# A change to a kernel

A Trainium2 kernel in raw Bass. Each change is traced through the code before it is run; then its result is given, and at the end why.

## The inputs

From the reference program:

~~~python
kernel_name = 'mk_pixart_seq_d1_seqx_r4_915f68'
~~~

The reference program's inputs, by name, type and shape:

~~~text
x: float32 [4, 512, 256]
cond_1024: float32 [4, 256]
ctx_768: float32 [4, 512, 192]
L0_xcond_ln1_w: float32 [256]
L0_xcond_ln1_b: float32 [256]
L0_xcond_g1_w: float32 [256, 256]
L0_xcond_g1_b: float32 [256]
L0_xcond_b1_w: float32 [256, 256]
L0_xcond_b1_b: float32 [256]
L0_xcond_ln2_w: float32 [256]
L0_xcond_ln2_b: float32 [256]
L0_xcond_g2_w: float32 [256, 256]
L0_xcond_g2_b: float32 [256]
L0_xcond_b2_w: float32 [256, 256]
L0_xcond_b2_b: float32 [256]
L0_xcond_sa_wq: float32 [256, 1024]
L0_xcond_sa_wkv: float32 [256, 2048]
L0_xcond_sa_wo: float32 [1024, 256]
L0_xcond_sa_bo: float32 [256]
L0_xcond_ca_lnc_w: float32 [192]
L0_xcond_ca_lnc_b: float32 [192]
L0_xcond_ca_wq: float32 [256, 1024]
L0_xcond_ca_wkv: float32 [192, 2048]
L0_xcond_ca_wo: float32 [1024, 256]
L0_xcond_ca_bo: float32 [256]
L0_xcond_ff_w1: float32 [256, 1024]
L0_xcond_ff_b1: float32 [1024]
L0_xcond_ff_w2: float32 [1024, 256]
L0_xcond_ff_b2: float32 [256]
~~~

## The kernel

This version passes the check below. Parts that the changes do not touch are left out, as marked.

~~~python
import concourse.bass as bass
from concourse import mybir
from contextlib import ExitStack
F32 = mybir.dt.float32
F32R = mybir.dt.float32r
I32 = mybir.dt.int32
ALU = mybir.AluOpType
ACT = mybir.ActivationFunctionType
AX = mybir.AxisListType
NB = 4
N = 512
TT = N // 128
D = 256
KT = D // 128
DC = 192
CK = DC // KT
DH = 64
H = 16
NP = H // 2
FF = 4 * D
FT = FF // 128
EPS = 1e-5
NEWTON = 3
RSQRT_GUESS = float(0x5F3759DF)
QKV = 3 * 128
WQKV = KT * QKV
WPACK = WQKV + D
T_BLOCKS = 2 * TT
S_TILES = 2 * TT
X_ROUNDS = 4
AHEAD = TT
RING = (("S", 4), ("T", 0), ("S", 5), ("S", 6), ("S", 7), ("T", 1), ("T", 2), ("T", 3),
        ("T", 4), ("T", 5), ("S", 8), ("T", 6), ("S", 9), ("T", 7), ("S", 10), ("S", 11))
CROSS = NP
def build(nc, x_d, ctx_d, pack_d, cond_d, ada_d, cols_d, ctxln_d, rows_d, w1_d, w2_d, rope_d, out_d):
    stack = ExitStack()
    with stack:
        attention_only = ExitStack()
        def sb(name, shape, dt=F32, where=stack):
            return where.enter_context(nc.sbuf_tensor(name, shape, dt))
        def sem(name):
            return stack.enter_context(nc.semaphore(name))
# ... lines 43 to 46 left out
        zero = sb("zero", [128, 1])
# ... lines 48 to 60 left out
        y = sb("y", [128, N])
        def asb(name, shape, dt=F32):
            return sb(name, shape, dt, attention_only)
        ctx_hi = asb("ctx_hi", [128, NB, KT, N], F32R)
        ctx_lo = asb("ctx_lo", [128, NB, KT, N], F32R)
        ctx_in = asb("ctx_rows", [128, NB, TT, DC])
        ctx_ln = asb("ctx_ln", [CK, 2, KT])
        ada_w = asb("ada_w", [128, 4, KT, D])
        rope = asb("rope", [128, 2, TT, 4, DH])
        w_raw = asb("w_raw", [128, WPACK])
        w_hi = asb("w_hi", [128, WQKV], F32R)
        w_lo = asb("w_lo", [128, WQKV], F32R)
# ... lines 73 to 77 left out
        q_hi = asb("q_hi", [128, 2, 2, N], F32R)
        q_lo = asb("q_lo", [128, 2, 2, N], F32R)
        k_parts = asb("k_parts", [128, 2, 2, N], F32R)
        v = asb("v", [128, 2, TT, 128])
        probs = asb("probs", [128, S_TILES, N])
        probs_t = asb("probs_t", [128, T_BLOCKS, N])
        neg_max = asb("neg_max", [128, 2, S_TILES])
# ... lines 85 to 98 left out
        ps = stack.enter_context(nc.psum_tensor("ps", [128, 8, N], F32))
        def ring_ps(kind, n):
            return ps[:, RING.index((kind, n if kind == "T" or n >= AHEAD else n + S_TILES)) % 4, :]
        av_ps = ps[:, 4, :]
        proj_ps = (ps[:, 5, :], ps[:, 7, :])
# ... lines 104 to 110 left out
        ctx_loaded = sem("ctx_loaded")
# ... lines 112 to 119 left out
        ln_split = sem("ln_split")
        biased = sem("biased")
        w_loaded = sem("w_loaded")
        w_step = sem("w_step")
        w_split = sem("w_split")
        wo_step = sem("wo_step")
        wo_split = sem("wo_split")
        projected = sem("projected")
        roped = sem("roped")
        v_ready = sem("v_ready")
        rot_ready = sem("rot_ready")
        qk_turned = sem("qk_turned")
        qk_high = sem("qk_high")
        qk_low = sem("qk_low")
        scored = sem("scored")
        maxed = sem("maxed")
# ... lines 136 to 143 left out
        o_projected = sem("o_projected")
        o_added = sem("o_added")
# ... lines 146 to 155 left out
        X, C = 0, 1
# ... lines 157 to 162 left out
        place = {}
        for n, (kind, b, ada) in enumerate(order):
            place[(kind, b, len([1 for o in order[:n] if o[0] == kind and o[1] == b]))] = n
        def norms(phase, s):
            which = (after_self, after_cross)[phase].get(s, [])
            return [place[(kind, b, (phase + 1) if kind == X else 0)] for kind, b in which]
        def x_norms_before(n):
            return sum(1 for kind, _, _ in order[:n] if kind == X)
        UNITS = 4 * 2 * NP
        X_READ = 3 * TT + 2 + 3 * NEWTON
        def run_slots(eng, slot, norm):
            done = NB
            for phase in range(2):
                first = phase * NP
                with eng.Fori(first, first + NP - 1) as w:
                    for b in range(NB):
                        slot(w * 4 + b, b, w, phase, phase, [], done)
                w = first + NP - 1
                for b in range(NB):
                    after = phase if b < NB - 1 else phase + 1
                    lns = norms(phase, b)
                    slot(4 * w + b, b, w, phase, after if after < 2 else None, lns, done)
                    done += len(lns)
                for n in norms(phase, NB):
                    norm(n)
                    done += 1
        def source(n):
            kind, b, _ = order[n]
            return (x[:, b, :, :], 128) if kind == X else (ctx_in[:, b, :, :], CK)
        ADA_STEPS = 4 * 2 * KT
        block = stack.enter_context(nc.Block())
        @block.sync
        def _(sp):
            sp.dma_start(x[:, 0, :, :], x_d[0].rearrange("(t p) d -> p t d", p=128)).then_inc(x_in[0], 16)
            sp.dma_start(w_raw[:, :], pack_d[0]).then_inc(w_loaded, 16)
            for b in range(1, NB):
                sp.dma_start(x[:, b, :, :], x_d[b].rearrange("(t p) d -> p t d", p=128)).then_inc(x_in[b], 16)
            for b in range(NB):
                sp.dma_start(ctx_in[:, b, :, :], ctx_d[b].rearrange("(t p) d -> p t d", p=128))\
                  .then_inc(ctx_loaded, 16)
            with sp.Fori(1, 2 * NP) as w:
                sp.wait_ge(wo_split, w)
                sp.dma_start(w_raw[:, :], pack_d[bass.ds(w, 1), :, :].rearrange("a p c -> p (a c)"))\
                  .then_inc(w_loaded, 16)
            sp.wait_ge(ln_split, 2 * place[(C, NB - 1, 0)] + 2)
            sp.dma_start(w1_raw[:, :, :], w1_d).then_inc(ffw_loaded, 16)
            sp.dma_start(w2_raw[:, :, :], w2_d).then_inc(ffw_loaded, 16)
            with sp.Fori(0, NB) as b:
                sp.wait_ge(y_added, b + 1)
                sp.dma_start(out_d[bass.ds(b, 1), :, :].rearrange("a (t p) d -> p (a t) d", p=128),
                             x[:, bass.ds(b, 1), :, :].rearrange("p a t d -> p (a t) d")).then_inc(stored, 16)
            sp.wait_ge(stored, 16 * NB)
        @block.gpsimd
        def _(pool):
            pool.memset(ident[:, :], 0.0).then_inc(ident_ready, 1)
            pool.memset(zero[:, :], 0.0).then_inc(zero_ready, 1)
            pool.wait_ge(ident_ready, 1)
            pool.affine_select(out=ident[:, :], in_=ident[:, :], compare_op=ALU.not_equal, fill=1.0,
                               base=0, pattern=[[-1, 128]], channel_multiplier=1).then_inc(ident_ready, 1)
            def split_w(w):
                pool.wait_ge(w_loaded, 16 * w + 16)
                raw = w_raw[:, 0:WQKV]
                pool.tensor_tensor(w_hi[:, :], raw, zero[:, :].broadcast_to([128, WQKV]), ALU.add).then_inc(w_step, 1)
                pool.wait_ge(w_step, w + 1)
                pool.tensor_tensor(w_lo[:, :], raw, w_hi[:, :], ALU.subtract).then_inc(w_split, 1)
            def split_wo(w):
                raw = w_raw[:, WQKV:WPACK]
                pool.tensor_tensor(wo_hi[:, :], raw, zero[:, :].broadcast_to([128, D]), ALU.add).then_inc(wo_step, 1)
                pool.wait_ge(wo_step, w + 1)
                pool.tensor_tensor(wo_lo[:, :], raw, wo_hi[:, :], ALU.subtract)\
                    .then_inc(wo_split, 1)
            def add_rotation(u, tt):
                pool.wait_ge(roped, 4 * u + tt + 1)
                a = rot_a[:, tt % 2, :, :].unsqueeze(2).broadcast_to([128, 4, 2, DH])
                c = rot_b[:, tt % 2, :, :].unsqueeze(2).broadcast_to([128, 4, 2, DH])
                pool.tensor_tensor(rotated[:, tt, :, :, :], a, c, ALU.add).then_inc(rot_ready, 1)
            def add_bias(n):
                kind, b, _ = order[n]
                if kind == X:
                    k = sum(1 for kind, _, _ in order[:n] if kind == X) // NB
                    pool.wait_ge(ln_step, X_READ * (n + 1))
                    pool.tensor_tensor(x[:, b, :, :], x[:, b, :, :],
                                       bias_rows[:, k, :].unsqueeze(1).broadcast_to([128, TT, D]),
                                       ALU.add).then_inc(biased, 1)
            pool.wait_ge(zero_ready, 1)
            split_w(0)
            for tt in range(TT):
                add_rotation(0, tt)
            pool.wait_ge(rows_in, 16)
            for n in range(NB):
                add_bias(n)
            def slot(u, b, w, phase, after, lns, done):
                if after is not None:
                    for tt in range(TT):
                        if tt == 0:
                            pool.wait_ge(qk_turned, 4 * u + 4)
                        add_rotation(u + 1, tt)
                        if tt == 0 and b == 0:
                            split_wo(w)
                if b == 2 and not (isinstance(w, int) and w == 2 * NP - 1):
                    pool.wait_ge(projected, 16 * w + 16)
                    split_w(w + 1)
                for n in lns:
                    add_bias(n)
            run_slots(pool, slot, add_bias)
        @block.scalar
        def _(act):
# ... lines 270 to 275 left out
            def norm(n):
                kind, b, ada = order[n]
                rows = source(n)[1]
                for r in range(KT):
                    act.wait_ge(ln_turned, 2 * n + r + 1)
                    if 2 * n + r > 0:
                        act.wait_ge(ln_split, 2 * n + r)
                    if kind == X:
                        scale, shift = ada_scale[:, ada, r, b:b + 1], ada_shift[:, ada, r, b:b + 1]
                    else:
                        scale, shift = ctx_ln[:, 0, r:r + 1], ctx_ln[:, 1, r:r + 1]
                    act.activation(y[0:rows, :], side_ps[0:rows, :], ACT.Identity, bias=shift, scale=scale)\
                       .then_inc(ln_scaled, 1)
            def keep_v(u, par, tt):
                act.wait_ge(projected, 4 * u + tt + 1)
                act.copy(v[:, par, tt, :], proj_ps[tt % 2][:, 2 * 128:QKV]).then_inc(v_ready, 1)
            def high(u, par, r):
                act.wait_ge(qk_turned, 4 * u + r + 1)
                dst = (k_parts if r % 2 else q_hi)[:, par, r // 2, :]
                act.copy(dst, side_ps).then_inc(qk_high, 1)
            def exp(u, par, i):
                act.wait_ge(maxed, 8 * u + i + 1)
                act.activation(probs[:, i, :], ring_ps("S", i), ACT.Exp, bias=neg_max[:, par, i:i + 1],
                               accum_out=row_sum[:, par, i:i + 1]).then_inc(exped, 1)
            def keep_turned(u, j):
                act.wait_ge(turned, 8 * u + j + 1)
                act.copy(probs_t[:, j, :], ring_ps("T", j)).then_inc(probs_t_ready, 1)
            act.wait_ge(cols_in, 32)
            act.wait_ge(ada_step, ADA_STEPS)
            norm(0)
            for tt in range(TT):
                keep_v(0, 0, tt)
            for r in range(X_ROUNDS):
                high(0, 0, r)
            for n in range(1, NB):
                norm(n)
            for i in range(AHEAD):
                exp(0, 0, i)
            def slot(u, b, w, phase, after, lns, done):
                par, nxt = b % 2, (b + 1) % 2
                v1 = (lambda tt: keep_v(u + 1, nxt, tt)) if after is not None else (lambda tt: None)
                hi1 = (lambda r: high(u + 1, nxt, r)) if after is not None else (lambda r: None)
                e1 = (lambda i: exp(u + 1, nxt, i)) if after is not None else (lambda i: None)
                v1(0)
                v1(1)
                exp(u, par, 4)
                keep_turned(u, 0)
                v1(2)
                exp(u, par, 5)
                v1(3)
                exp(u, par, 6)
                exp(u, par, 7)
                keep_turned(u, 1)
                keep_turned(u, 2)
                keep_turned(u, 3)
                hi1(0)
                keep_turned(u, 4)
                hi1(1)
                keep_turned(u, 5)
                e1(0)
                hi1(2)
                keep_turned(u, 6)
                e1(1)
                hi1(3)
                keep_turned(u, 7)
                e1(2)
                act.wait_ge(averaged, 4 * u + 4)
                act.copy(o_hi[:, :], av_ps).then_inc(o_high, 1)
                e1(3)
                for n in lns:
                    norm(n)
            run_slots(act, slot, norm)
            act.wait_ge(projected, 4 * UNITS)
            act.wait_ge(ffw_loaded, 32)
            act.copy(w1_hi[:, :, :], w1_raw[:, :, :]).then_inc(ffw_high, 1)
            act.copy(w2_hi[:, :, :], w2_raw[:, :, :]).then_inc(ffw_high, 1)
            with act.Fori(0, NB) as b:
                for f in range(FT):
# ... lines 354 to 359 left out
        def _(pe):
            pe.wait_ge(ada_in, 32)
            for m in range(4):
                for kt in range(KT):
                    for kc in range(KT):
                        mm = pe.matmul(proj_ps[1][:, (m * KT + kt) * NB:(m * KT + kt + 1) * NB],
                                       ada_w[:, m, kc, kt * 128:(kt + 1) * 128], cond[:, kc, :],
                                       start=(kc == 0), stop=(kc == KT - 1))
            mm.then_inc(ada_mm, 1)
            pe.wait_ge(ident_ready, 2)
            def parts(out, a_hi, a_lo, b_hi, b_lo, first=True, last=True):
                pe.matmul(out, a_hi, b_hi, start=first, stop=False)
                pe.matmul(out, a_hi, b_lo, start=False, stop=False)
                return pe.matmul(out, a_lo, b_hi, start=False, stop=last)
            def norm(n):
                rows = source(n)[1]
                pe.wait_ge(ln_step, X_READ * (n + 1))
                for r in range(KT):
                    if 2 * n + r > 0:
                        pe.wait_ge(ln_scaled, 2 * n + r)
                    for tt in range(TT):
                        mm = pe.transpose(side_ps[0:rows, tt * 128:(tt + 1) * 128],
                                          z[:, tt, r * rows:(r + 1) * rows], ident[:, :])
                    mm.then_inc(ln_turned, 1)
            def project(u, b, w, phase, tt, first=False):
                cut = slice(tt * 128, (tt + 1) * 128)
                if tt == 0:
                    pe.wait_ge(ln_split, 2 * place[(X, b, phase)] + 2)
                    pe.wait_ge(w_split, w + 1)
                if not (first and tt < 2):
                    pe.wait_ge(roped, 4 * u + tt - 1)
                out = proj_ps[tt % 2]
                if phase == 0:
                    for kt in range(KT):
                        c = slice(kt * QKV, (kt + 1) * QKV)
                        mm = parts(out[:, 0:QKV], xn_hi[:, b, kt, cut], xn_lo[:, b, kt, cut],
                                   w_hi[:, c], w_lo[:, c], kt == 0, kt == KT - 1)
                else:
                    if tt == 0:
                        pe.wait_ge(ln_split, 2 * place[(C, b, 0)] + 2)
                    for kt in range(KT):
                        c = slice(kt * 128, (kt + 1) * 128)
                        parts(out[:, 0:128], xn_hi[:, b, kt, cut], xn_lo[:, b, kt, cut],
                              w_hi[:, c], w_lo[:, c], kt == 0, kt == KT - 1)
                    for kt in range(KT):
                        c = slice(KT * 128 + kt * 256, KT * 128 + (kt + 1) * 256)
                        mm = parts(out[:, 128:QKV], ctx_hi[0:CK, b, kt, cut], ctx_lo[0:CK, b, kt, cut],
                                   w_hi[0:CK, c], w_lo[0:CK, c], kt == 0, kt == KT - 1)
                mm.then_inc(projected, 1)
            def turn_qk(u, r, done, first=False):
                if r == 0:
                    pe.wait_ge(rot_ready, 4 * u + 4)
                    pe.wait_ge(ln_scaled, 2 * done)
                if not (first and r == 0):
                    pe.wait_ge(qk_low, 4 * u + r)
                for tt in range(TT):
                    mm = pe.transpose(side_ps[:, tt * 128:(tt + 1) * 128],
                                      rotated[:, tt, 2 * (r % 2) + r // 2, :, :].rearrange("p a d -> p (a d)"), ident[:, :])
                mm.then_inc(qk_turned, 1)
            def claim(kind, n, u):
                pos = RING.index((kind, n))
                before, m = RING[pos - 4]
                count = 8 * u + m + (1 if pos >= 4 else -7)
                if not (pos < 4 and before == "T") and not (isinstance(u, int) and count <= 0):
                    pe.wait_ge(exped if before == "S" else probs_t_ready, count)
                return ps[:, pos % 4, :]
            def score(u, par, i):
                h, cut = i // TT, slice(i % TT * 128, (i % TT + 1) * 128)
                if i % TT == 0:
                    pe.wait_ge(qk_low, 4 * u + 2 * h + 2)
                bank = claim("S", i, u) if i >= AHEAD else claim("S", i + S_TILES, u - 1)
                pe.matmul(bank, q_hi[:, par, h, cut], k_parts[:, par, h, :], start=True, stop=False)
                pe.matmul(bank, q_lo[:, par, h, cut], k_parts[:, par, h, :], start=False, stop=True)\
                  .then_inc(scored, 1)
            def turn_probs(u, j):
                h, kt = divmod(j, TT)
                if kt == 0:
                    pe.wait_ge(normed, 8 * u + TT * h + TT)
                bank = claim("T", j, u)
                for qt in range(TT):
                    mm = pe.transpose(bank[:, qt * 128:(qt + 1) * 128],
                                      probs[:, TT * h + qt, kt * 128:(kt + 1) * 128], ident[:, :])
                mm.then_inc(turned, 1)
            def average(u, par, kt):
                if kt == 0:
                    pe.wait_ge(v_ready, 4 * u + 4)
                pe.wait_ge(probs_t_ready, 8 * u + TT + kt + 1)
                for h in range(2):
                    mm = pe.matmul(av_ps[DH * h:DH * h + DH, :], v[:, par, kt, DH * h:DH * h + DH],
                                   probs_t[:, TT * h + kt, :], start=(kt == 0), stop=(kt == TT - 1))
                mm.then_inc(averaged, 1)
            def project_out(u, w, r):
                if r == 0:
                    pe.wait_ge(o_low, u + 1)
                    pe.wait_ge(wo_split, w + 1)
                for t in range(2):
                    cut = slice((2 * r + t) * 128, (2 * r + t + 1) * 128)
                    mm = parts(out_ps[r][:, t * D:(t + 1) * D], o_hi[:, cut], o_lo[:, cut], wo_hi[:, :], wo_lo[:, :])
                mm.then_inc(o_projected, 1)
            norm(0)
            for tt in range(TT):
                project(0, 0, 0, 0, tt, first=True)
            for r in range(X_ROUNDS):
                turn_qk(0, r, 1, first=True)
            pe.wait_ge(qk_low, X_ROUNDS)
            for n in range(1, NB):
                norm(n)
            for i in range(AHEAD):
                score(0, 0, i)
            def slot(u, b, w, phase, after, lns, done):
                par, b1 = b % 2, (b + 1) % NB
                w1 = w if b < NB - 1 else w + 1
                j1 = (lambda tt: project(u + 1, b1, w1, after, tt)) if after is not None else (lambda tt: None)
                x1 = (lambda r: turn_qk(u + 1, r, done)) if after is not None else (lambda r: None)
                s1 = (lambda i: score(u + 1, 1 - par, i)) if after is not None else (lambda i: None)
                j1(0)
                j1(1)
                score(u, par, 4)
                turn_probs(u, 0)
                j1(2)
                score(u, par, 5)
                j1(3)
                score(u, par, 6)
                score(u, par, 7)
                turn_probs(u, 1)
                turn_probs(u, 2)
                turn_probs(u, 3)
                x1(0)
                turn_probs(u, 4)
                x1(1)
                turn_probs(u, 5)
                average(u, par, 0)
                s1(0)
                x1(2)
                turn_probs(u, 6)
                average(u, par, 1)
                s1(1)
                x1(3)
                turn_probs(u, 7)
                average(u, par, 2)
                s1(2)
                average(u, par, 3)
                s1(3)
                if lns:
                    pe.wait_ge(qk_low, 4 * u + (8 if after is not None else 4))
                for n in lns:
                    norm(n)
                if lns:
                    pe.wait_ge(ln_scaled, 2 * (lns[-1] + 1))
                for r in range(2):
                    project_out(u, w, r)
            run_slots(pe, slot, norm)
            pe.wait_ge(ffw_split, 2)
            pe.wait_ge(ln_split, 2 * len(order))
            with pe.Fori(0, NB) as b:
                def hidden(f):
                    if f >= 4:
                        pe.wait_ge(hid_ready, 8 * b + f - 3)
                    cut = slice(f * 128, (f + 1) * 128)
                    for kt in range(KT):
                        hi = xn_hi[:, bass.ds(b, 1), kt, :].rearrange("p a n -> p (a n)")
                        lo = xn_lo[:, bass.ds(b, 1), kt, :].rearrange("p a n -> p (a n)")
                        mm = parts(ps[:, f % 4, :], w1_hi[:, kt, cut], w1_lo[:, kt, cut], hi, lo,
                                   kt == 0, kt == KT - 1)
                    mm.then_inc(hid_mm, 1)
                def down(f):
                    pe.wait_ge(hid_split, 8 * b + f + 1)
                    for tt in range(TT):
                        out = ps[:, 4 + tt // 2, tt % 2 * D:(tt % 2 + 1) * D]
                        cut = slice(tt * 128, (tt + 1) * 128)
                        hi, lo = hid_hi[:, f % 4, cut], hid_lo[:, f % 4, cut]
                        for n, (a, c) in enumerate(((hi, w2_hi), (hi, w2_lo), (lo, w2_hi))):
                            mm = pe.matmul(out, a, c[:, f, :], start=(f == 0 and n == 0 and tt % 2 == 0),
                                           stop=(f == FT - 1 and n == 2), skip_group_check=True)
                    mm.then_inc(y_step, 1)
                hidden(0)
                hidden(1)
# ... lines 537 to 541 left out
        def _(dve):
            dve.wait_ge(ada_mm, 1)
            dve.wait_ge(cols_in, 32)
            def gamma(a, kt, beta=0):
                at = ((2 * a + beta) * KT + kt) * NB
                return proj_ps[1][:, at:at + NB]
            def col(j, kt):
                return cols[:, j * KT + kt:j * KT + kt + 1]
# ... lines 550 to 554 left out
            for a, kt in sets:
                dve.scalar_tensor_tensor(ada_gb[:, a, kt, :], ada_g1[:, a, kt, :], col(4 * a + 1, kt),
                                         gamma(a, kt, 1), ALU.mult, ALU.add).then_inc(ada_step, 1)
            for a, kt in sets:
                dve.tensor_scalar(ada_scale[:, a, kt, :], ada_g1[:, a, kt, :], col(4 * a, kt), None, ALU.mult)\
# ... lines 560 to 564 left out
            def norm(n):
                kind, b, _ = order[n]
                src, rows = source(n)
                sublayer = sum(1 for other in order[:n] if other[0] == X) // NB
                if kind == X and sublayer > 0:
                    dve.wait_ge(o_added, 2 * (4 * (NP * sublayer - 1) + b) + 2)
                for tt in range(TT):
                    dve.bn_stats(stats[:, tt, :], src[:, tt, :]).then_inc(ln_step, 1)
                dve.wait_ge(ln_step, X_READ * n + TT)
                for tt in range(TT):
                    dve.bn_aggr(mean_var[:, tt, :], stats[:, tt, :]).then_inc(ln_step, 1)
                dve.wait_ge(ln_step, X_READ * n + 2 * TT)
                dve.tensor_scalar(var_eps[:, :], mean_var[:, :, 1], EPS, None, ALU.add).then_inc(ln_step, 1)
                at = X_READ * n + 2 * TT + 1
                dve.wait_ge(ln_step, at)
                dve.tensor_scalar(rstd[:, :].bitcast(I32), var_eps[:, :].bitcast(I32), -0.5, RSQRT_GUESS,
                                  ALU.mult, ALU.add).then_inc(ln_step, 1)
                for _ in range(NEWTON):
                    dve.wait_ge(ln_step, at + 1)
                    dve.tensor_tensor(newton[:, :], rstd[:, :], rstd[:, :], ALU.mult).then_inc(ln_step, 1)
                    dve.wait_ge(ln_step, at + 2)
                    dve.scalar_tensor_tensor(newton[:, :], newton[:, :], -0.5, var_eps[:, :], ALU.mult, ALU.mult)\
                       .then_inc(ln_step, 1)
                    dve.wait_ge(ln_step, at + 3)
                    dve.scalar_tensor_tensor(rstd[:, :], newton[:, :], 1.5, rstd[:, :], ALU.add, ALU.mult)\
                       .then_inc(ln_step, 1)
                    at += 3
                dve.wait_ge(ln_step, at + 1)
                for tt in range(TT):
                    dve.tensor_scalar(z[:, tt, 0:KT * rows], src[:, tt, :], mean_var[:, tt, 0:1],
                                      rstd[:, tt:tt + 1], ALU.subtract, ALU.mult).then_inc(ln_step, 1)
                hi, lo = (xn_hi, xn_lo) if kind == X else (ctx_hi, ctx_lo)
                for r in range(KT):
                    dve.wait_ge(ln_scaled, 2 * n + r + 1)
                    dve.tensor_copy(hi[0:rows, b, r, :], y[0:rows, :]).then_inc(ln_rounded, 1)
                    dve.wait_ge(ln_rounded, 2 * n + r + 1)
                    dve.tensor_tensor(lo[0:rows, b, r, :], y[0:rows, :], hi[0:rows, b, r, :], ALU.subtract)\
                       .then_inc(ln_split, 1)
            def rotate(u, tt):
                dve.wait_ge(v_ready, 4 * u + tt + 1)
                if tt >= 2:
                    dve.wait_ge(rot_ready, 4 * u + tt - 1)
                qk = proj_ps[tt % 2][:, 0:2 * 128].rearrange("p (g d) -> p g d", g=4)
                dve.tensor_tensor(rot_a[:, tt % 2, :, :], qk, rope[:, 0, tt, :, :], ALU.mult)
                swapped = proj_ps[tt % 2][:, 0:2 * 128].rearrange("p (g s d) -> p g s d", g=4, s=2)[:, :, ::-1, :]
                dve.tensor_tensor(rot_b[:, tt % 2, :, :].rearrange("p g (s d) -> p g s d", s=2), swapped,
                                  rope[:, 1, tt, :, :].rearrange("p g (s d) -> p g s d", s=2), ALU.mult)\
                   .then_inc(roped, 1)
            def low(u, par, r):
                dve.wait_ge(qk_high, 4 * u + r + 1)
                h = r // 2
                if r % 2 == 0:
                    dve.tensor_tensor(q_lo[:, par, h, :], side_ps, q_hi[:, par, h, :], ALU.subtract)\
                       .then_inc(qk_low, 1)
                else:
                    k = k_parts[DH:128, par, h, :]
                    dve.tensor_tensor(k, side_ps[DH:128, :], k, ALU.subtract).then_inc(qk_low, 1)
            def peak(u, par, i):
                dve.wait_ge(scored, 8 * u + i + 1)
                dve.tensor_reduce(neg_max[:, par, i:i + 1], ring_ps("S", i), AX.X, ALU.max, negate=True)\
                   .then_inc(maxed, 1)
            def invert(u, par, h):
                dve.wait_ge(exped, 8 * u + TT * h + TT)
                cut = slice(TT * h, TT * h + TT)
                dve.reciprocal(row_inv[:, par, cut], row_sum[:, par, cut]).then_inc(inverted, 1)
            def normalise(u, par, i):
                if i % TT == 0:
                    dve.wait_ge(inverted, 2 * u + i // TT + 1)
                dve.tensor_scalar(probs[:, i, :], probs[:, i, :], row_inv[:, par, i:i + 1], None, ALU.mult)\
                   .then_inc(normed, 1)
            dve.wait_ge(x_in[0], 16)
            norm(0)
            dve.wait_ge(rope_in, 16)
            for tt in range(TT):
# ... lines 639 to 641 left out
            for n in range(1, NB):
                dve.wait_ge(x_in[n], 16)
                norm(n)
            dve.wait_ge(ctx_loaded, 16 * NB)
            for i in range(AHEAD):
                peak(0, 0, i)
            def slot(u, b, w, phase, after, lns, done):
                par, nxt = b % 2, (b + 1) % 2
                rot1 = (lambda tt: rotate(u + 1, tt)) if after is not None else (lambda tt: None)
                lo1 = (lambda r: low(u + 1, nxt, r)) if after is not None else (lambda r: None)
                p1 = (lambda i: peak(u + 1, nxt, i)) if after is not None else (lambda i: None)
                invert(u, par, 0)
                normalise(u, par, 0)
                normalise(u, par, 1)
                rot1(0)
                normalise(u, par, 2)
                normalise(u, par, 3)
                rot1(1)
                peak(u, par, 4)
                rot1(2)
                peak(u, par, 5)
                rot1(3)
                peak(u, par, 6)
                peak(u, par, 7)
                lo1(0)
                invert(u, par, 1)
                for i in range(TT, S_TILES):
                    normalise(u, par, i)
                lo1(1)
                p1(0)
                lo1(2)
                p1(1)
                lo1(3)
                p1(2)
                dve.wait_ge(o_high, u + 1)
                dve.tensor_tensor(o_lo[:, :], av_ps, o_hi[:, :], ALU.subtract).then_inc(o_low, 1)
                p1(3)
                for n in lns:
                    norm(n)
                dve.wait_ge(biased, NB * phase + b + 1)
                for r in range(2):
                    dve.wait_ge(o_projected, 2 * u + r + 1)
                    rows = x[:, b, 2 * r:2 * r + 2, :]
                    dve.tensor_tensor(rows, out_ps[r].rearrange("p (t d) -> p t d", d=D), rows, ALU.add)\
                       .then_inc(o_added, 1)
            run_slots(dve, slot, norm)
            dve.wait_ge(ffw_high, 1)
            dve.tensor_tensor(w1_lo[:, :, :], w1_raw[:, :, :], w1_hi[:, :, :], ALU.subtract).then_inc(ffw_split, 1)
            dve.wait_ge(ffw_high, 2)
            dve.tensor_tensor(w2_lo[:, :, :], w2_raw[:, :, :], w2_hi[:, :, :], ALU.subtract).then_inc(ffw_split, 1)
            dve.wait_ge(biased, 3 * NB)
            with dve.Fori(0, NB) as b:
# ... lines 694 to 705 left out
def rotation_table():
    import numpy as np
    inv = np.float32(1.0) / np.float32(10000.0) ** (np.arange(0, DH, 2, dtype=np.float32) / np.float32(DH))
    angle = np.arange(N, dtype=np.float32)[:, None] * inv[None, :]
    cos, sin = np.cos(angle), np.sin(angle)
    both = np.stack([np.concatenate([cos, cos], 1), np.concatenate([-sin, sin], 1)])
    both = both.reshape(2, TT, 128, 1, DH).transpose(2, 0, 1, 3, 4)
    factor = np.array([DH ** -0.5] * 2 + [1.0] * 2, np.float32).reshape(1, 1, 1, 4, 1)
    return np.ascontiguousarray(both * factor, np.float32)
def kernel(**inputs):
# ... lines 716 to 718 left out
    def get(name):
        return np.asarray(inputs[name if name in inputs else "L0_xcond_" + name])
    def by_rows(a, tiles):
        return a.reshape(tiles, -1, a.shape[-1]).transpose(1, 0, 2)
    def pairs(a, apart):
        a = a.reshape(-1, NP, 2, DH // 2, 2) if apart else a.reshape(-1, NP, 2, 2, DH // 2)
        if apart:
            a = a.transpose(0, 1, 2, 4, 3)
        return a.reshape(-1, NP, 128).transpose(1, 0, 2)
    mid = H * DH
    pack = np.zeros((2 * NP, 128, WPACK), np.float32)
    for first, kind in ((0, "sa"), (CROSS, "ca")):
# ... lines 731 to 759 left out
    args = [nc.dram_tensor(n, a.shape, mybir.dt.from_np(a.dtype), kind="ExternalInput").ap()
            for n, a in arrays.items()]
    out = nc.dram_tensor("out", (NB, N, D), F32, kind="ExternalOutput").ap()
# ... lines 763 to 765 left out
~~~

## The check

Each version is built for the chip and then run in the instruction-level simulator with its race detector on. The run must end, and the outputs must be finite and agree with the reference within bounds. A version can fail by a data race, a semaphore race, a deadlock, NaN or inf, wrong values, a read of memory that it has not written, or a refusal by the build. The simulator fills memory that was never written with NaN and refuses most reads of bytes that still belong to an earlier tile.

## Change 1, to the kernel above

~~~diff
--- before.py
+++ after.py
@@ -28,9 +28,9 @@
 T_BLOCKS = 2 * TT
 S_TILES = 2 * TT
 X_ROUNDS = 4
-AHEAD = TT
-RING = (("S", 4), ("T", 0), ("S", 5), ("S", 6), ("S", 7), ("T", 1), ("T", 2), ("T", 3),
-        ("T", 4), ("T", 5), ("S", 8), ("T", 6), ("S", 9), ("T", 7), ("S", 10), ("S", 11))
+AHEAD = 5
+RING = (("T", 0), ("S", 5), ("T", 1), ("S", 6), ("T", 2), ("S", 7), ("T", 3), ("S", 8),
+        ("S", 9), ("T", 4), ("T", 5), ("S", 10), ("T", 6), ("S", 11), ("T", 7), ("S", 12))
 CROSS = NP
 def build(nc, x_d, ctx_d, pack_d, cond_d, ada_d, cols_d, ctxln_d, rows_d, w1_d, w2_d, rope_d, out_d):
     stack = ExitStack()
@@ -63,7 +63,7 @@
             return sb(name, shape, dt, attention_only)
         ctx_hi = asb("ctx_hi", [128, NB, KT, N], F32R)
         ctx_lo = asb("ctx_lo", [128, NB, KT, N], F32R)
-        ctx_in = asb("ctx_rows", [128, NB, TT, DC])
+        ctx_in = asb("ctx_rows", [128, NB - 1, TT, DC])
         ctx_ln = asb("ctx_ln", [CK, 2, KT])
         ada_w = asb("ada_w", [128, 4, KT, D])
         rope = asb("rope", [128, 2, TT, 4, DH])
@@ -78,7 +78,7 @@
         q_hi = asb("q_hi", [128, 2, 2, N], F32R)
         q_lo = asb("q_lo", [128, 2, 2, N], F32R)
         k_parts = asb("k_parts", [128, 2, 2, N], F32R)
-        v = asb("v", [128, 2, TT, 128])
+        v = asb("v", [128, NB, TT, 128])
         probs = asb("probs", [128, S_TILES, N])
         probs_t = asb("probs_t", [128, T_BLOCKS, N])
         neg_max = asb("neg_max", [128, 2, S_TILES])
@@ -176,19 +176,21 @@
                 first = phase * NP
                 with eng.Fori(first, first + NP - 1) as w:
                     for b in range(NB):
-                        slot(w * 4 + b, b, w, phase, phase, [], done)
+                        slot(w * 4 + b, b, w, phase, (phase, phase), [], done)
                 w = first + NP - 1
                 for b in range(NB):
-                    after = phase if b < NB - 1 else phase + 1
+                    ahead = tuple(phase if b + k < NB else (1 if phase == 0 else None) for k in (1, 2))
                     lns = norms(phase, b)
-                    slot(4 * w + b, b, w, phase, after if after < 2 else None, lns, done)
+                    slot(4 * w + b, b, w, phase, ahead, lns, done)
                     done += len(lns)
                 for n in norms(phase, NB):
                     norm(n)
                     done += 1
+        def if_any(which, step):
+            return step if which is not None else lambda *args: None
         def source(n):
             kind, b, _ = order[n]
-            return (x[:, b, :, :], 128) if kind == X else (ctx_in[:, b, :, :], CK)
+            return (x[:, b, :, :], 128) if kind == X else (ctx_in[:, b % (NB - 1), :, :], CK)
         ADA_STEPS = 4 * 2 * KT
         block = stack.enter_context(nc.Block())
         @block.sync
@@ -197,13 +199,19 @@
             sp.dma_start(w_raw[:, :], pack_d[0]).then_inc(w_loaded, 16)
             for b in range(1, NB):
                 sp.dma_start(x[:, b, :, :], x_d[b].rearrange("(t p) d -> p t d", p=128)).then_inc(x_in[b], 16)
-            for b in range(NB):
+            for b in range(NB - 1):
                 sp.dma_start(ctx_in[:, b, :, :], ctx_d[b].rearrange("(t p) d -> p t d", p=128))\
                   .then_inc(ctx_loaded, 16)
-            with sp.Fori(1, 2 * NP) as w:
-                sp.wait_ge(wo_split, w)
-                sp.dma_start(w_raw[:, :], pack_d[bass.ds(w, 1), :, :].rearrange("a p c -> p (a c)"))\
-                  .then_inc(w_loaded, 16)
+            for first, end in ((1, NP + 1), (NP + 1, 2 * NP)):
+                with sp.Fori(first, end) as w:
+                    sp.wait_ge(w_split, w)
+                    sp.wait_ge(wo_split, w)
+                    sp.dma_start(w_raw[:, :], pack_d[bass.ds(w, 1), :, :].rearrange("a p c -> p (a c)"))\
+                      .then_inc(w_loaded, 16)
+                if first == 1:
+                    sp.wait_ge(ln_split, 2 * place[(C, 0, 0)] + 2)
+                    sp.dma_start(ctx_in[:, 0, :, :], ctx_d[NB - 1].rearrange("(t p) d -> p t d", p=128))\
+                      .then_inc(ctx_loaded, 16)
             sp.wait_ge(ln_split, 2 * place[(C, NB - 1, 0)] + 2)
             sp.dma_start(w1_raw[:, :, :], w1_d).then_inc(ffw_loaded, 16)
             sp.dma_start(w2_raw[:, :, :], w2_d).then_inc(ffw_loaded, 16)
@@ -219,12 +227,6 @@
             pool.wait_ge(ident_ready, 1)
             pool.affine_select(out=ident[:, :], in_=ident[:, :], compare_op=ALU.not_equal, fill=1.0,
                                base=0, pattern=[[-1, 128]], channel_multiplier=1).then_inc(ident_ready, 1)
-            def split_w(w):
-                pool.wait_ge(w_loaded, 16 * w + 16)
-                raw = w_raw[:, 0:WQKV]
-                pool.tensor_tensor(w_hi[:, :], raw, zero[:, :].broadcast_to([128, WQKV]), ALU.add).then_inc(w_step, 1)
-                pool.wait_ge(w_step, w + 1)
-                pool.tensor_tensor(w_lo[:, :], raw, w_hi[:, :], ALU.subtract).then_inc(w_split, 1)
             def split_wo(w):
                 raw = w_raw[:, WQKV:WPACK]
                 pool.tensor_tensor(wo_hi[:, :], raw, zero[:, :].broadcast_to([128, D]), ALU.add).then_inc(wo_step, 1)
@@ -245,23 +247,23 @@
                                        bias_rows[:, k, :].unsqueeze(1).broadcast_to([128, TT, D]),
                                        ALU.add).then_inc(biased, 1)
             pool.wait_ge(zero_ready, 1)
-            split_w(0)
             for tt in range(TT):
                 add_rotation(0, tt)
             pool.wait_ge(rows_in, 16)
             for n in range(NB):
                 add_bias(n)
-            def slot(u, b, w, phase, after, lns, done):
-                if after is not None:
-                    for tt in range(TT):
+            pool.wait_ge(qk_turned, X_ROUNDS)
+            for tt in range(TT):
+                add_rotation(1, tt)
+            def slot(u, b, w, phase, ahead, lns, done):
+                for tt in range(TT):
+                    if ahead[1] is not None:
                         if tt == 0:
-                            pool.wait_ge(qk_turned, 4 * u + 4)
-                        add_rotation(u + 1, tt)
-                        if tt == 0 and b == 0:
-                            split_wo(w)
-                if b == 2 and not (isinstance(w, int) and w == 2 * NP - 1):
-                    pool.wait_ge(projected, 16 * w + 16)
-                    split_w(w + 1)
+                            pool.wait_ge(qk_turned, 4 * u + 8)
+                        add_rotation(u + 2, tt)
+                    if tt == 0 and b == 0:
+                        pool.wait_ge(w_loaded, 16 * w + 16)
+                        split_wo(w)
                 for n in lns:
                     add_bias(n)
             run_slots(pool, slot, add_bias)
@@ -286,9 +288,9 @@
                         scale, shift = ctx_ln[:, 0, r:r + 1], ctx_ln[:, 1, r:r + 1]
                     act.activation(y[0:rows, :], side_ps[0:rows, :], ACT.Identity, bias=shift, scale=scale)\
                        .then_inc(ln_scaled, 1)
-            def keep_v(u, par, tt):
+            def keep_v(u, b, tt):
                 act.wait_ge(projected, 4 * u + tt + 1)
-                act.copy(v[:, par, tt, :], proj_ps[tt % 2][:, 2 * 128:QKV]).then_inc(v_ready, 1)
+                act.copy(v[:, b, tt, :], proj_ps[tt % 2][:, 2 * 128:QKV]).then_inc(v_ready, 1)
             def high(u, par, r):
                 act.wait_ge(qk_turned, 4 * u + r + 1)
                 dst = (k_parts if r % 2 else q_hi)[:, par, r // 2, :]
@@ -300,6 +302,10 @@
             def keep_turned(u, j):
                 act.wait_ge(turned, 8 * u + j + 1)
                 act.copy(probs_t[:, j, :], ring_ps("T", j)).then_inc(probs_t_ready, 1)
+            def round_w(w):
+                act.wait_ge(w_loaded, 16 * w + 16)
+                act.copy(w_hi[:, :], w_raw[:, 0:WQKV]).then_inc(w_step, 1)
+            round_w(0)
             act.wait_ge(cols_in, 32)
             act.wait_ge(ada_step, ADA_STEPS)
             norm(0)
@@ -309,39 +315,43 @@
                 high(0, 0, r)
             for n in range(1, NB):
                 norm(n)
+            for tt in range(TT):
+                keep_v(1, 1, tt)
             for i in range(AHEAD):
                 exp(0, 0, i)
-            def slot(u, b, w, phase, after, lns, done):
-                par, nxt = b % 2, (b + 1) % 2
-                v1 = (lambda tt: keep_v(u + 1, nxt, tt)) if after is not None else (lambda tt: None)
-                hi1 = (lambda r: high(u + 1, nxt, r)) if after is not None else (lambda r: None)
-                e1 = (lambda i: exp(u + 1, nxt, i)) if after is not None else (lambda i: None)
-                v1(0)
-                v1(1)
-                exp(u, par, 4)
+            def slot(u, b, w, phase, ahead, lns, done):
+                par = b % 2
+                v2 = if_any(ahead[1], lambda tt: keep_v(u + 2, (b + 2) % NB, tt))
+                hi1 = if_any(ahead[0], lambda r: high(u + 1, 1 - par, r))
+                e1 = if_any(ahead[0], lambda i: exp(u + 1, 1 - par, i))
                 keep_turned(u, 0)
-                v1(2)
                 exp(u, par, 5)
-                v1(3)
+                keep_turned(u, 1)
                 exp(u, par, 6)
+                hi1(0)
+                keep_turned(u, 2)
                 exp(u, par, 7)
-                keep_turned(u, 1)
-                keep_turned(u, 2)
+                v2(0)
+                hi1(1)
                 keep_turned(u, 3)
-                hi1(0)
-                keep_turned(u, 4)
-                hi1(1)
-                keep_turned(u, 5)
+                v2(1)
                 e1(0)
                 hi1(2)
+                e1(1)
+                keep_turned(u, 4)
+                keep_turned(u, 5)
+                hi1(3)
+                e1(2)
                 keep_turned(u, 6)
-                e1(1)
-                hi1(3)
+                v2(2)
+                e1(3)
                 keep_turned(u, 7)
-                e1(2)
+                e1(4)
                 act.wait_ge(averaged, 4 * u + 4)
                 act.copy(o_hi[:, :], av_ps).then_inc(o_high, 1)
-                e1(3)
+                v2(3)
+                if b == 1 and not (isinstance(w, int) and w == 2 * NP - 1):
+                    round_w(w + 1)
                 for n in lns:
                     norm(n)
             run_slots(act, slot, norm)
@@ -440,12 +450,12 @@
                     mm = pe.transpose(bank[:, qt * 128:(qt + 1) * 128],
                                       probs[:, TT * h + qt, kt * 128:(kt + 1) * 128], ident[:, :])
                 mm.then_inc(turned, 1)
-            def average(u, par, kt):
+            def average(u, b, kt):
                 if kt == 0:
                     pe.wait_ge(v_ready, 4 * u + 4)
                 pe.wait_ge(probs_t_ready, 8 * u + TT + kt + 1)
                 for h in range(2):
-                    mm = pe.matmul(av_ps[DH * h:DH * h + DH, :], v[:, par, kt, DH * h:DH * h + DH],
+                    mm = pe.matmul(av_ps[DH * h:DH * h + DH, :], v[:, b, kt, DH * h:DH * h + DH],
                                    probs_t[:, TT * h + kt, :], start=(kt == 0), stop=(kt == TT - 1))
                 mm.then_inc(averaged, 1)
             def project_out(u, w, r):
@@ -464,44 +474,45 @@
             pe.wait_ge(qk_low, X_ROUNDS)
             for n in range(1, NB):
                 norm(n)
+            for tt in range(TT):
+                project(1, 1, 0, 0, tt)
             for i in range(AHEAD):
                 score(0, 0, i)
-            def slot(u, b, w, phase, after, lns, done):
-                par, b1 = b % 2, (b + 1) % NB
-                w1 = w if b < NB - 1 else w + 1
-                j1 = (lambda tt: project(u + 1, b1, w1, after, tt)) if after is not None else (lambda tt: None)
-                x1 = (lambda r: turn_qk(u + 1, r, done)) if after is not None else (lambda r: None)
-                s1 = (lambda i: score(u + 1, 1 - par, i)) if after is not None else (lambda i: None)
-                j1(0)
-                j1(1)
-                score(u, par, 4)
+            def slot(u, b, w, phase, ahead, lns, done):
+                par, w2 = b % 2, (w if b < NB - 2 else w + 1)
+                j2 = if_any(ahead[1], lambda tt: project(u + 2, (b + 2) % NB, w2, ahead[1], tt))
+                x1 = if_any(ahead[0], lambda r: turn_qk(u + 1, r, done))
+                s1 = if_any(ahead[0], lambda i: score(u + 1, 1 - par, i))
                 turn_probs(u, 0)
-                j1(2)
                 score(u, par, 5)
-                j1(3)
+                turn_probs(u, 1)
                 score(u, par, 6)
+                x1(0)
+                turn_probs(u, 2)
                 score(u, par, 7)
-                turn_probs(u, 1)
-                turn_probs(u, 2)
+                j2(0)
+                x1(1)
                 turn_probs(u, 3)
-                x1(0)
-                turn_probs(u, 4)
-                x1(1)
-                turn_probs(u, 5)
-                average(u, par, 0)
+                j2(1)
                 s1(0)
                 x1(2)
+                s1(1)
+                turn_probs(u, 4)
+                turn_probs(u, 5)
+                x1(3)
+                average(u, b, 0)
+                s1(2)
                 turn_probs(u, 6)
-                average(u, par, 1)
-                s1(1)
-                x1(3)
+                j2(2)
+                average(u, b, 1)
+                s1(3)
                 turn_probs(u, 7)
-                average(u, par, 2)
-                s1(2)
-                average(u, par, 3)
-                s1(3)
+                average(u, b, 2)
+                s1(4)
+                average(u, b, 3)
+                j2(3)
                 if lns:
-                    pe.wait_ge(qk_low, 4 * u + (8 if after is not None else 4))
+                    pe.wait_ge(qk_low, 4 * u + (8 if ahead[0] is not None else 4))
                 for n in lns:
                     norm(n)
                 if lns:
@@ -565,6 +576,8 @@
             def norm(n):
                 kind, b, _ = order[n]
                 src, rows = source(n)
+                if (kind, b) == (C, NB - 1):
+                    dve.wait_ge(ctx_loaded, 16 * NB)
                 sublayer = sum(1 for other in order[:n] if other[0] == X) // NB
                 if kind == X and sublayer > 0:
                     dve.wait_ge(o_added, 2 * (4 * (NP * sublayer - 1) + b) + 2)
@@ -632,6 +645,10 @@
                     dve.wait_ge(inverted, 2 * u + i // TT + 1)
                 dve.tensor_scalar(probs[:, i, :], probs[:, i, :], row_inv[:, par, i:i + 1], None, ALU.mult)\
                    .then_inc(normed, 1)
+            def low_w(w):
+                dve.wait_ge(w_step, w + 1)
+                dve.tensor_tensor(w_lo[:, :], w_raw[:, 0:WQKV], w_hi[:, :], ALU.subtract).then_inc(w_split, 1)
+            low_w(0)
             dve.wait_ge(x_in[0], 16)
             norm(0)
             dve.wait_ge(rope_in, 16)
@@ -642,40 +659,49 @@
             for n in range(1, NB):
                 dve.wait_ge(x_in[n], 16)
                 norm(n)
-            dve.wait_ge(ctx_loaded, 16 * NB)
+            dve.wait_ge(ctx_loaded, 16 * (NB - 1))
+            for tt in range(TT):
+                rotate(1, tt)
             for i in range(AHEAD):
                 peak(0, 0, i)
-            def slot(u, b, w, phase, after, lns, done):
+            invert(0, 0, 0)
+            for i in range(TT):
+                normalise(0, 0, i)
+            def slot(u, b, w, phase, ahead, lns, done):
                 par, nxt = b % 2, (b + 1) % 2
-                rot1 = (lambda tt: rotate(u + 1, tt)) if after is not None else (lambda tt: None)
-                lo1 = (lambda r: low(u + 1, nxt, r)) if after is not None else (lambda r: None)
-                p1 = (lambda i: peak(u + 1, nxt, i)) if after is not None else (lambda i: None)
-                invert(u, par, 0)
-                normalise(u, par, 0)
-                normalise(u, par, 1)
-                rot1(0)
-                normalise(u, par, 2)
-                normalise(u, par, 3)
-                rot1(1)
-                peak(u, par, 4)
-                rot1(2)
+                rot2 = if_any(ahead[1], lambda tt: rotate(u + 2, tt))
+                lo1 = if_any(ahead[0], lambda r: low(u + 1, nxt, r))
+                p1 = if_any(ahead[0], lambda i: peak(u + 1, nxt, i))
+                n1 = if_any(ahead[0], lambda i: normalise(u + 1, nxt, i))
                 peak(u, par, 5)
-                rot1(3)
                 peak(u, par, 6)
+                lo1(0)
                 peak(u, par, 7)
-                lo1(0)
+                rot2(0)
+                lo1(1)
                 invert(u, par, 1)
                 for i in range(TT, S_TILES):
                     normalise(u, par, i)
-                lo1(1)
                 p1(0)
+                rot2(1)
                 lo1(2)
                 p1(1)
                 lo1(3)
                 p1(2)
+                rot2(2)
+                p1(3)
+                p1(4)
+                if ahead[0] is not None:
+                    invert(u + 1, nxt, 0)
+                n1(0)
+                n1(1)
                 dve.wait_ge(o_high, u + 1)
                 dve.tensor_tensor(o_lo[:, :], av_ps, o_hi[:, :], ALU.subtract).then_inc(o_low, 1)
-                p1(3)
+                n1(2)
+                n1(3)
+                rot2(3)
+                if b == 1 and not (isinstance(w, int) and w == 2 * NP - 1):
+                    low_w(w + 1)
                 for n in lns:
                     norm(n)
                 dve.wait_ge(biased, NB * phase + b + 1)
~~~

### Trace

1. Hunks in order.
- AHEAD goes from 4 to 5, with a new 16-entry RING (PSUM banks 0-3).
- ctx_in goes from 4 to 3 row blocks; v goes from 2 to 4 blocks.
- run_slots passes a pair `ahead`; if_any is new; source takes `b % (NB - 1)`.
- Sync: ctx block 3 is loaded late into block 0, and w_raw reloads also wait for w_split.
- Pool: split_w goes; rotations run for unit u+2; split_wo waits on w_loaded.
- Scalar: keep_v indexes b; round_w is added; the slot order is new.
- Tensor: project runs for u+2; turn_qk, score and average are reordered.
- Vector: ctx_loaded wait moves; low_w is added; rotate runs for u+2; half of normalise runs for u+1.

2. RING banks. Positions: T0,S5,T1,S6 | T2,S7,T3,S8 | S9,T4,T5,S10 | T6,S11,T7,S12. Does each claim protect its bank? S5 sits after S11 of the earlier unit and waits `exped` 8u+4. S6 waits for S12, 8u+5. T0 and T1 skip the wait, but average(u-1,3) had already waited for all eight `probs_t_ready`. S8 (unit u+1, item 0) waits for S6, exped 8u+7. T4 waits for S7, 8u+8. S12 waits for S10, 8u+11. `RING.index` finds ring_ps("S",4) as S12, bank 3, on all engines. The ring holds.

3. ctx_in block 0. ctx_d[3] is loaded after `sp.wait_ge(ln_split, 2 * place[(C, 0, 0)] + 2)`, which follows the last read of block 0 by that norm. norm(C,3) waits for 64. The first three loads are waited at 48 before the slots. Closed.

4. Weights. At w=0, round_w(0) waits w_loaded 16, and low_w(0) waits w_step 1. round_w(w+1) runs at b=1 after keep_v(4w+3, 3, 3), which waited for projected 16w+16; so every read of w_hi and w_lo for w is complete. PE's first use of w+1 is in slot b=2 and waits w_split w+2. The reload waits for w_split w and wo_split w, so ACT, DVE and Pool readers of w_raw are covered. For w=15 the reload and round are skipped. wo_hi is rewritten in slot 4w after qk_turned 4u+8, which follows project_out(4w-1) on PE. w_split and w_step keep a single incrementing engine each. Closed.

5. v and probs. v has one block per b, so unit u+2 does not touch the block of u. exp(u+1,0) follows keep_turned(u,3), and exp(u+1,4) follows keep_turned(u,7): the probs reads are done. The copies into F32R w_hi have the same form as `act.copy(w1_hi...)`. Space: v grows 4096 bytes, ctx_in falls 3072, so +1024 per partition; the total cannot be formed.

6. Rotation buffers. rotate(u+2,0) waits v_ready 4u+9, which needs j2(0), issued on PE after x1(0); x1(0) waited rot_ready 4u+8, so rot_a and rot_b are free. `rotated` for u+2 is written after qk_turned 4u+8. Proj banks: j2(0) waits roped 4u+7, and rotate itself waits v_ready, so both readers are done.

7. Could the slot cycle deadlock? PE x1(2) needs low(u+1,1); DVE does that after rot2(0), which needs j2(0), already issued. x1(3) needs low(u+1,2), which follows rot2(1) and j2(1), also earlier. e1(2) needs peak(u+1,2), after lo1(3); s1(2) follows x1(3). j2(3) needs rot2(1). No cycle in the steady slots. At the turn of phases, slot b=2 of w=7 now projects (X,0,1), so that norm must lie in slot 1; after_self is left out, so nothing is concluded there.

8. Output banks. out_ps is left out, but the printed lines constrain it. Ring banks are 0-3, av is 4, proj 5 and 7; side_ps is used 512 columns wide, leaving bank 6. out_ps[0] and out_ps[1] are each 512 fp32 wide, one full bank, so they share from 4-7. The wait
`pe.wait_ge(ln_scaled, 2 * (lns[-1] + 1))` right before project_out has a purpose only if project_out overwrites side_ps: turn_qk has its own `ln_scaled, 2 * done`. So one out_ps half is side_ps. If the halves were instead the two proj banks, project_out(u,w,1) would follow j2(3) in bank 7 with no wait for rotate(u+2,3), a race of its own, since o_low is issued before rot2(3). A split between banks 4 and 5 would avoid both, but leaves that ln_scaled wait without a use.

9. What orders turn_qk(u+1,0), writing side_ps in slot u, after DVE's
`dve.tensor_tensor(rows, out_ps[r]..., rows, ALU.add)` of unit u-1? PE has no wait on o_added. Before the change, turn_qk waited `rot_ready, 4 * u + 4` (with its own u), and those rotations came from rot1 in the same DVE slot, after the preceding slot's o_added. That supplied the order indirectly.

10. The same question after the change, with u=1. x1(0) is turn_qk(2,0). It waits rot_ready 12, from roped 12, which is rot2(3) in DVE slot 0. In that slot the order is `rot2(3)`, optional norms, then the biased wait and the two o_added reads. So rot_ready 12 can be reached before the reads. Its qk_low wait is 8, low(1,3), also slot 0 and earlier. ln_scaled 2*done concerns the old norms only.

11. Earlier PE waits in slot 1 are next. turn_probs(1,0) waits normed 12, from n1(0..3) in DVE slot 0, before the additions. score(1,5) waits exped 12; score(1,6) waits exped 13, from peak(1,4), again slot 0 before the additions. turn_probs(1,1) has no ring wait. So none reaches past o_added 2. score(1,7) claims S7 after S5 and waits exped 14, which depends on peak(1,5), the first DVE work of slot 1 and therefore after the additions. It comes after x1(0), too late.

12. Consequence: PE issues project_out(0), then four transposes, a score, four transposes, a score, then x1(0) into bank 6 while DVE may be reading that bank for o_added. The Trainium skill's PSUM page says TensorE writing and VectorE reading one bank and quadrant must be semaphore-guarded; the hardware does not stall. The average into bank 4 is safe by contrast: probs_t_ready 8u+5 depends on normed 8u+8, in DVE slot u.

13. Weighing. Ring, weights, v and ctx_in close. The open pair is turn_qk(u+1,0) against the output addition of u-1, present in the first loop trip, well before the phase turn where a deadlock is merely possible. The residual doubt is the unprinted binding of out_ps. The forecast is a data race on the side bank.

Verdict before the run: it fails with a data race (chance of passing: 22 in 100).

### Result

The version failed with a data race.

~~~text
PsumBankConflict: PSUM bank conflict (core 0): PE WRITE(ps) and the earlier DVE READ(ps) both use PSUM bank 6, partitions 0-31, and nothing orders them: the earlier instruction is DVE instruction #188 and engine PE is only synchronized with DVE instructions through #186.
Prior Instruction I-5405 : DVE TensorTensor wait:S[o_projected]>=R[DVE_tmp_5332] out=[dt.float32@x_set+512:[[4096, 128], [1, 512]]] in=[dt.float32@ps_set+3072:[[4096, 128], [1, 512]], dt.float32@x_set+512:[[4096, 128], [1, 512]]] op=AluOpType.add  update:S[o_added]++1
Current Instruction I-2137 :  PE Matmult wait:S[qk_low]>=R[PE_tmp_1966] out=[dt.float32@ps_set+3072:[[4096, 128], [1, 128]]] in=[dt.float32@ident_set:[[128, 128], [1, 128]], dt.float32@rotated_set:[[2048, 128], [1, 128]]] start_tensor_calc=True stop_tensor_calc=True is_transpose=True tile_size=(128, 128) tile_position=(0, 0) 
~~~

## Trying a fix

Steps 9 to 12 found it. DVE #188 is unit 0's `o_added` addition: `x_set+512` makes it `r` = 1, reading bank 6. The Matmult is `turn_qk(2, 0)` in slot 1. PE knows DVE only through #186, likely `rot2(3)`. `turn_qk` must wait for `o_added`.

~~~diff
--- before.py
+++ after.py
@@ -421,4 +421,6 @@
                     pe.wait_ge(rot_ready, 4 * u + 4)
                     pe.wait_ge(ln_scaled, 2 * done)
+                    if not first:
+                        pe.wait_ge(o_added, 2 * u - 2)
                 if not (first and r == 0):
                     pe.wait_ge(qk_low, 4 * u + r)
~~~

Inside `turn_qk`, `u` is the next unit, so `2 * u - 2` counts both additions of every unit already projected out. Those follow `project_out` in the preceding slot and need nothing from this one, so no cycle arises; `turn_qk(1, 0)` waits for 0. Only DVE increments `o_added`. The doubts are the norm placement in left-out `after_self`, where `project` now runs a slot earlier, the SBUF total, and the overlay of the feed-forward buffers. Chance of passing: 77 in 100.

The patched version deadlocked.

~~~text
DeadlockException: Deadlock detected!
simulate(): machine quiescent with 57 timeline(s) still parked — deadlock:
  core 0 I-1684: parked on SemWait { wait: SyncWait { sync_type: semaphore, id: 136, ant_name: Some("turned"), wait_mode: sem_ge_imm, wait_value: Some(511), wait_reg: None }, receive_overhead_ns: 8 }
  core 0 I-1686: parked on DeviceAcquire { device: Engine { engine: Activation, component: WAIT_STAGE }, role: OTHER, parts: DeviceParts { mask: 65535, mode: 0 } }
  core 0 I-1688: parked on DeviceAcquire { device: Engine { engine: Activation, component: WAIT_STAGE }, role: OTHER, parts: DeviceParts { mask: 65535, mode: 0 } }
  core 0 I-1690: parked on DeviceAcquire { device: Engine { engine: Activation, component: WAIT_STAGE }, role: OTHER, parts: DeviceParts { mask: 65535, mode: 0 } }
[cut]
~~~

### A second try, on top of the first

The bank 6 race is gone, and a second fault that it hid now shows. In `turned` >= 511, the count `8 * u + j + 1` makes it `keep_turned(63, 6)`, the last unit; the rest of the list is cut. PE must issue `turn_probs(63, 6)` first. The new `RING` puts ("T", 6) at position 12, so `claim` takes position 8, ("S", 9), as the holder of bank 0. It waits for `exped` 8 * 63 + 9 + 1 = 514. ("S", 9) is score 1 of the next unit, which the last unit lacks, and `exped` ends at 512. The old ring had T0 to T7 follow no such entry. A repair can name the real holder, position 4, ("T", 2). No other T entry follows an S of 8 or more, and S5 and S6 look back to S11 and S12, which exist. `claim` is where the holder is chosen.

~~~diff
--- before.py
+++ after.py
@@ -432,4 +432,6 @@
                 pos = RING.index((kind, n))
                 before, m = RING[pos - 4]
+                if isinstance(u, int) and u == UNITS - 1 and pos >= 4 and before == "S" and m >= S_TILES:
+                    before, m = RING[pos - 8]
                 count = 8 * u + m + (1 if pos >= 4 else -7)
                 if not (pos < 4 and before == "T") and not (isinstance(u, int) and count <= 0):
~~~

For unit 63 the claim of T6 becomes `probs_t_ready` >= 8 * 63 + 3 = 507, which `average(63, 3, 0)` has already passed. The other last-slot claims stay within 512: T4 and S7 wait for `exped` 512 and 510. `u` is a plain integer there, so the loop slots are unchanged. What is left is the feed-forward part, first reached now, whose buffers overlay attention memory in lines partly left out; all earlier slots have run. Chance of passing: 85 in 100.

The patched version passed the check.

The runs confirm both cures together; neither edit was tested alone to a pass, and the patched version was not run on a chip. The `o_added` wait holds back the first `turn_qk` of a unit, and what PE issues behind it, by both additions of the unit two before it. That overlap was the race. The `claim` edit drops a wait that could never end, and adds no order beyond `average`. No part of the change is given up.

## Why change 1 failed

Before the change, the additions were ordered indirectly: `rot1` followed them in the DVE queue, so the wait on `rot_ready` implied them. The change issues `rot2(3)` of that unit a slot earlier, before the additions, so the same count no longer does. The Trainium skill's PSUM page requires a semaphore guard between a TensorE write and a VectorE read of one bank and quadrant; a wait that implies the read through queue order, as before, is enough. A chip would be harmed whenever they overlap (not run). The second fault breaks a plain rule: a wait must not ask for more increments than the program issues.

The trace in hindsight. Steps 9 to 12 decided the first fault. Step 8 inferred from the printed lines, with the binding of `out_ps` left out, that half of it shares bank 6; the message confirms it for r=1.

Step 2 is false where it says "The ring holds." It checked T4 and S12 but not T6, whose count passes the total of exps, 5 + 64·3 + 63·5 = 512, in the last unit. The second run showed that hang once the race was gone. Step 13 repeats the error: "Ring, weights, v and ctx_in close".

The phase-turn doubt of step 7 did not stop the patched version.

To carry over. When work is moved a unit further ahead, list every access, to PSUM or SBUF, that its old semaphore wait ordered only through queue position, and check that a wait still reaches past it. Also run each count derived from a ring for the last unit, where the next unit's entries do not exist.
